# A change to a kernel

A Trainium2 kernel in raw Bass. Each change is traced through the code before it is run; then its result is given, and at the end why.

## The inputs

From the reference program:

~~~python
kernel_name = 'mk_gnn_ffn_d2_gnn_r32_84ba40'
~~~

The reference program's inputs, by name, type and shape:

~~~text
x: float32 [3125, 256]
src: int32 [50000]
dst: int32 [50000]
edge_attr_3: float32 [50000, 3]
edge_weight: float32 [50000]
L0_gnn_weight: float32 [256, 256]
L0_gnn_learnable_diag: float32 [256]
L0_gnn_bias: float32 [256]
L0_ffn_gate_w: float32 [256, 16]
L0_ffn_gate_b: float32 [16]
L0_ffn_w1: float32 [16, 256, 512]
L0_ffn_b1: float32 [16, 512]
L0_ffn_w2: float32 [16, 512, 256]
L0_ffn_b2: float32 [16, 256]
L0_ffn_gamma: float32 [256]
L0_ffn_beta: float32 [256]
L1_gnn_W: float32 [256, 256]
L1_gnn_a_src: float32 [8, 32]
L1_gnn_a_dst: float32 [8, 32]
L1_gnn_edge_W: float32 [256, 3]
L1_gnn_edge_b: float32 [256]
L1_gnn_bias: float32 [256]
L1_ffn_W1: float32 [256, 1024]
L1_ffn_b1: float32 [1024]
L1_ffn_Wg: float32 [1024, 8]
L1_ffn_bg: float32 [8]
L1_ffn_Wd: float32 [8, 1024, 256]
L1_ffn_bd: float32 [8, 256]
~~~

## The kernel

This version passes the check below. Parts that the changes do not touch are left out, as marked.

~~~python
import concourse.bass as bass
from concourse import mybir
from concourse.alu_op_type import AluOpType as ALU
from contextlib import ExitStack, contextmanager
F32 = mybir.dt.float32
I32 = mybir.dt.int32
BF16 = mybir.dt.bfloat16
ACT = mybir.ActivationFunctionType
AX = mybir.AxisListType.X
P = 128
N = 3125
C = 256
KC = C // P
NT = (N + P - 1) // P
NPAD = NT * P
E = 50000
EP, EJ = 125, 400
G = 4
GE = G * P
NG = (E + NT * (GE - 1)) // GE
H, D = 8, 32
# ... lines 22 to 26 left out
EPS = 1e-5
# ... lines 28 to 34 stand in the diff
BIG = 2.0 ** 100
class Chain:
    def __init__(self, eng, sem):
        self.eng, self.sem, self.base, self.n = eng, sem, 0, 0
# ... lines 39 to 42 left out
    def turn(self, i, per):
        self.start, self.per = (self.base + self.n if not hasattr(self, "start") else self.start), per
        self.base, self.n = self.start + i * per, 0
    def end(self, turns):
        assert self.n == self.per, (self.n, self.per)
        self.base, self.n = self.start + turns * self.per, 0
        del self.start
class Pool_:
    def __init__(self, nc, ctx, tag):
        self.nc, self.ctx, self.tag = nc, ctx, tag
    def sb(self, name, shape, dt=F32):
        return self.ctx.enter_context(self.nc.sbuf_tensor(f"{self.tag}_{name}", shape, dt))
    def ps(self, name, shape, dt=F32):
        return self.ctx.enter_context(self.nc.psum_tensor(f"{self.tag}_{name}", shape, dt))
    def sem(self, name):
        sem = self.nc.alloc_semaphore(f"{self.tag}_{name}")
# ... lines 59 to 65 left out
def bc(ap, at, n):
    shape = list(ap.shape)
    ap = ap.unsqueeze(at)
    return ap.broadcast_to(shape[:at] + [n] + shape[at:])
# ... lines 70 to 78 left out
    ip = cst["ip"]
# ... lines 80 to 92 left out
            link(nc.vector.tensor_scalar(cst["ident"][:], cst["iota"][:], ip[:, 0:1], None, ALU.is_equal))
            link(nc.vector.tensor_copy(cst["identb"][:], cst["ident"][:]))
            link(nc.vector.memset(cst["ones"][:], 1.0))
def edge_keys(nc, a, A, cst, ek, rec1, unsorted, dump, x, s_x):
# ... lines 97 to 103 left out
    with nc.Block() as block:
# ... lines 105 to 138 left out
        def _(act):
            S = nc.scalar
            act.wait_ge(s_in, 64)
            S.copy(rec1[:EP, :, 0], src[:EP]).then_inc(s_rec, 1)
            S.copy(rec1[:EP, :, 1], dst[:EP]).then_inc(s_rec, 1)
            S.copy(rec1[:EP, :, 2:5], attr[:EP]).then_inc(s_rec, 1)
            S.copy(rec1[:EP, :, 6], w[:EP]).then_inc(s_rec, 1)
            act.wait_ge(s_rec, 4)
        @block.tensor
# ... lines 148 to 187 stand in the diff
    fill, zero = a.sb("fill", [P, G, 8]), a.sb("zero", [P, G, RW])
    below_ps, total_ps = a.ps("below", [P, 512]), [a.ps(f"total{k}", [P, 512]) for k in range(2)]
    wn, enc, encb, rest = a.sb("wn", [P, KC, 3]), a.sb("enc", [4, C]), a.sb("encb", [4, 3, C], BF16), a.sb("rest", [4, C])
    turned, row_ps = a.ps("turned", [P, 512]), [a.ps(f"row{k}", [P, 512]) for k in range(2)]
    s_chain, s_count, s_sums, s_fill, s_tail, s_rec = (a.sem(m) for m in ("chain", "count", "sums", "fill", "tail", "rec"))
    s_edge, s_over, s_act, s_std, s_wide, s_row, s_seen = (
# ... lines 194 to 196 left out
    with nc.Block() as block:
# ... lines 198 to 234 left out
        def _(dve):
            link, V = Chain(dve, s_chain), nc.vector
            of = [ek[k][:EP] for k in range(2)]
            link(V.tensor_tensor(mask[:EP], bc(of[0], 1, K), bc(cst["iota"][:EP, 0:K], 2, EJ), ALU.is_equal))
# ... lines 239 to 248 left out
            link(V.tensor_copy(w["total"][:], total_ps[0][:, 0:K]))
            link(V.tensor_tensor_scan(first[:], w["total"][:], w["total"][:], 0.0, ALU.add, ALU.max))
            link(V.tensor_tensor(first[:], first[:], w["total"][:], ALU.subtract))
# ... lines 252 to 256 left out
            link(V.tensor_reduce(posf[:EP], seen[:EP].rearrange("p k j -> p j k"), AX, ALU.add))
            V.tensor_copy(rec1[:EP, :, 7], posf[:EP]).then_inc(s_rec, 1)
            dve.wait_ge(s_over, K)
# ... lines 260 to 272 stand in the diff
        def _(pe):
            pe.wait_ge(s_wn, 16)
            for o in range(KC):
                last = nc.tensor.transpose(turned[0:3, o * P:(o + 1) * P], wn[:, o, :], cst["ident"][:])
# ... lines 277 to 279 left out
            nc.tensor.matmul(total_ps[0][:, 0:K], cst["ones"][:EP, :], count[:EP, 0, :], start=True, stop=True).then_inc(s_sums, 1)
            pe.wait_ge(s_count, 2)
# ... lines 282 to 289 stand in the diff
            sp.wait_ge(s_fill, 3)
            sp.dma_start(tab1[E:E + GE].rearrange("(p q) r -> p (q r)", p=P),
# ... lines 292 to 306 left out
def order_edges(nc, a, cst, rec, table, mask, seen, unsorted):
# ... lines 308 to 311 left out
    before, count, total, base = (a.sb(m, [P, NT]) for m in ("before", "count", "total", "base"))
    posf = a.sb("posf", [P, EJ])
    ix = [a.sb(f"ix{s}", [P, B], I32) for s in range(2)]
    rw = [a.sb(f"rw{s}", [P, B, 8]) for s in range(2)]
    below_ps, total_ps = a.ps("below_ps", [P, 512]), a.ps("total_ps", [P, 512])
    s_chain, s_count, s_sums, s_back, s_begin = (a.sem(m) for m in ("chain", "count", "sums", "back", "begin"))
    s_full, s_free = [a.sem(f"full{s}") for s in range(2)], [a.sem(f"free{s}") for s in range(2)]
    with nc.Block() as block:
# ... lines 320 to 331 left out
                    link(V.tensor_tensor(m, bc(digit[:EP], 1, K), bc(cst["iota"][:EP, 0:K], 2, EJ), ALU.is_equal))
# ... lines 333 to 364 left out
                    nc.tensor.matmul(total_ps[:, 0:K], cst["ones"][:EP, :], count[:EP, 0:K], start=True, stop=True).then_inc(s_sums, 1)
# ... lines 366 to 380 left out
        def _(sp):
            with guarded(sp, only_if):
                for d in range(len(digits)):
                    for s in range(2):
                        sp.wait_ge(s_free[s], (d + 1) * turns * 16 * B)
                    if d + 1 < len(digits):
                        sp.dma_start(rec[:EP], table[0:E].rearrange("(p j) r -> p j r", p=EP)).then_inc(s_back, 16)
                        sp.wait_ge(s_back, 16 * (d + 1))
# ... lines 389 to 399 stand in the diff
    spot = a.sb("spot", [P, 2])
# ... lines 401 to 403 left out
    p_m = [a.ps(f"p_m{s}", [P, G, C]) for s in range(2)]
    p_line, p_end = a.ps("p_line", [P, 2 * G * P], BF16), a.ps("p_end", [P, 512])
    p_cnt = p_end[:, P:P + BC]
    (s_chain, s_ix, s_hot, s_turned, s_hott, s_eth, s_mm, s_rw, s_id, s_go, s_fields, s_rcb, s_rct, s_place, s_prep,
     s_line, s_seg, s_back, s_isend, s_cnt, s_penn, s_clear, s_lines) = (a.sem(m) for m in (
         "chain", "ix", "hot", "turned", "hott", "eth", "mm", "rw", "id", "go", "fields", "rcb", "rct", "place", "prep",
         "line", "seg", "back", "isend", "cnt", "penn", "clear", "lines"))
    s_tile, s_free = [a.sem(f"tile{s}") for s in range(8)], [a.sem(f"free{s}") for s in range(RS)]
# ... lines 412 to 418 stand in the diff
    with nc.Block() as block:
# ... lines 420 to 430 stand in the diff
            def store_seg(t):
                w = len(groups(t)) * G * H8
                sp.wait_ge(s_seg, t + 1)
# ... lines 434 to 441 stand in the diff
                    store_seg(g // BG)
                if g % 6 == 5 and g // 6 < E0:
                    e = g // 6
                    sp.dma_start(wts["w1"][:, e], A["L0_ffn_w1"][e].rearrange("(k p) f -> p k f", p=P)).then_inc(s_w1, 16)
# ... lines 446 to 452 stand in the diff
        def _(dve):
            link, V = Chain(dve, s_chain), nc.vector
# ... lines 455 to 464 stand in the diff
                part, spare = low[:, 0:len(gs)], dump[:, 0:len(gs)]
                link(V.tensor_tensor(part, pos, spare, ALU.subtract))
                link(V.tensor_tensor(part, part, real, ALU.mult))
                V.tensor_tensor(ix[:, at, :], part, spare, ALU.add).then_inc(s_ix, 1)
            def attributes(t):
                gs, f = groups(t), fields[t % 2]
# ... lines 471 to 488 left out
                V.tensor_tensor(et[g % ES][:, 0:G * P].rearrange("p (q d) -> p q d", q=G), bc(cst["iota"][:], 1, G),
                                bc(rows[:, g, :, 1], 2, P), ALU.is_equal).then_inc(s_hot, 1)
# ... lines 491 to 513 left out
            link(V.tensor_scalar(spot[:, 0:1], cst["ip"][:], float(ZROW), None, ALU.add))
            link(V.tensor_scalar(spot[:, 1:2], spot[:, 0:1], -1.0, None, ALU.mult))
            records(0)
# ... lines 517 to 525 stand in the diff
                messages(g)
                if g % BG == 2 and t + 1 < NB:
# ... lines 528 to 534 stand in the diff
            T = nc.tensor
            def turn(g):
                t, k, to = g // BG, g % BG, p_hot[g % 2]
# ... lines 538 to 541 left out
                T.transpose(to[:, G * P:(G + 1) * P], rcb[t % 2][:, k * G:(k + 1) * G, :].rearrange("p q f -> p (q f)"),
                            cst["identb"][:]).then_inc(s_rct, 1)
                for q in range(G):
# ... lines 545 to 557 stand in the diff
                pe.wait_ge(s_prep, t + 1)
                if t:
                    pe.wait_ge(s_lines, t)
                T.transpose(p_line[0:w, 0:P], prep[:].rearrange("p c h -> p (c h)")[:, 0:w], cst["identb"][:]).then_inc(s_line, 1)
# ... lines 562 to 567 left out
            def count(t):
                gs = groups(t)
                pe.wait_ge(s_isend, t + 1)
                for g in gs:
                    for q in range(G):
                        c = (g - gs[0]) * G + q
                        last = T.matmul(p_cnt[:, c:c + 1], et[g % ES][:, q * P:(q + 1) * P], isend[:, c * H8:c * H8 + 1],
                                        start=True, stop=True)
# ... lines 576 to 591 stand in the diff
            S = nc.scalar
            def copy_turned(g):
# ... lines 594 to 596 left out
                S.copy(hott[g % 2][:].rearrange("p q d -> p (q d)"), p_hot[g % 2][:, 0:G * P]).then_inc(s_hott, 1)
# ... lines 598 to 613 left out
            def ids(g):
# ... lines 615 to 625 left out
            def copy_ends(t):
# ... lines 627 to 630 left out
                S.copy(isend[:, 0:w], p_end[:, 0:w]).then_inc(s_isend, 1)
# ... lines 632 to 650 stand in the diff
                pool.sem_inc(s_go, 1)
                for q in range(G):
                    nc.gpsimd.indirect_dma_start(
# ... lines 654 to 660 stand in the diff
    hot = [a.sb(f"hot{s}", [P, G, P]) for s in range(2)]
    low = [a.sb(f"low{s}", [P, G]) for s in range(2)]
    part = [a.ps(f"part{s}", [P, 512]) for s in range(2)]
    s_chain, s_hot, s_mm, s_took, s_bias = (a.sem(m) for m in ("chain", "hot", "mm", "took", "bias"))
    s_rows = [a.sem(f"rows{s}") for s in range(RS)]
    with nc.Block() as block:
# ... lines 667 to 680 left out
        def _(dve):
# ... lines 682 to 687 left out
                V.tensor_tensor(hot[g % 2][:], bc(cst["iota"][:], 1, G), bc(low[g % 2][:], 2, P),
                                ALU.is_equal).then_inc(s_hot, 1)
            def take(g):
                b = dve.value_load(gb[0:1, g:g + 1], min_val=0, max_val=NT - 1)
                to = agg[:, bass.ds(b, 1), :].rearrange("p a c -> p (a c)")
# ... lines 693 to 714 left out
HW = H * (D + 1)
HR = C + H
HN = C + H
# ... lines 718 to 749 left out
    def __init__(self, a, tag, per=None):
        self.per = per or TB
# ... lines 752 to 759 left out
        at = self.of(c)
# ... lines 761 to 769 left out
        at = self.of(c)
# ... lines 771 to 773 left out
        at = self.of(c)
# ... lines 775 to 779 left out
    two = range(2)
# ... lines 781 to 787 left out
    s_store = [a.sem(f"store{s}") for s in two]
# ... lines 789 to 912 left out
        top = [a.sb(f"top{r}", [P, NT]) for r in range(ranks)]
# ... lines 914 to 919 left out
                link(V.tensor_scalar(rev[:], cst["iota"][:, 0:K], -1.0, float(K), ALU.mult, ALU.add))
# ... lines 921 to 928 left out
                        link(V.tensor_tensor(eq[:], bc(cst["iota"][:, 0:K], 1, NT), bc(key, 2, K), ALU.is_equal))
# ... lines 930 to 946 left out
def route(nc, a, cst, keys, ranks, K, S, experts, gather_at, scatter_at, first_load=None):
    J = ranks * NT
    mask, room = a.sb("mask", [P, K, J], BF16), a.sb("room", [P, K * max(J, S)])
    seen = room[:, 0:K * J].rearrange("p (k j) -> p k j", j=J)
    cmp = room[0:1, 0:S * K].rearrange("p (s k) -> p s k", k=K)
    before, count, groups, ends, base = (a.sb(m, [P, K]) for m in ("before", "count", "groups", "ends", "base"))
    ti, posf, posi, part = a.sb("ti", [P, K], I32), a.sb("posf", [P, J]), a.sb("posi", [P, J], I32), a.sb("part", [P, J], I32)
# ... lines 954 to 956 left out
    JP = 5
    PARTS = J // JP
    hot, code = ([a.sb(f"{m}{s}", shape, BF16) for s in range(2)] for m, shape in (("hot", [P, JP, P]), ("code", [P, JP, 3, S])))
    at, late = a.sb("at", [P, S]), a.sb("late", [P, S])
    below_ps, total_ps, p_code = a.ps("below", [P, 512]), a.ps("total", [P, 512]), a.ps("p_code", [P, 512])
# ... lines 962 to 976 left out
            link(V.tensor_tensor(mask[:], bc(keys[:], 1, K), bc(cst["iota"][:, 0:K], 2, J), ALU.is_equal))
# ... lines 978 to 1004 left out
                link(V.tensor_tensor(to[:, :, 0, :], bc(cst["iota"][:, 0:S], 1, JP), bc(slot[:, js], 2, S), ALU.is_equal))
                link(V.tensor_tensor(to[:, :, 1, :], to[:, :, 0, :], bc(column[:, js], 2, S), ALU.mult))
                link(V.tensor_scalar(to[:, :, 2, :], to[:, :, 0, :], cst["ip"][:, 0:1], None, ALU.mult))
                V.tensor_tensor(hot[i % 2][:], bc(cst["iota"][:], 1, JP), bc(lane[:, js], 2, P), ALU.is_equal).then_inc(s_hot, 1)
            link(V.tensor_tensor(cmp, bc(cst["iota"][0:1, 0:S], 2, K), bc(ends[0:1], 1, S), ALU.is_ge))
# ... lines 1010 to 1025 left out
            nc.tensor.matmul(total_ps[:, 0:K], cst["ones"][:], count[:], start=True, stop=True).then_inc(s_sums, 1)
# ... lines 1027 to 1032 left out
def run_experts(nc, a, cst, tiles, count, experts, gather_at, scatter_at, rows_table, w1, b1t, FC, w2, b2, func, ytable,
                ready):
    RS = 3
    two, slots = range(2), range(RS)
# ... lines 1037 to 1177 left out
    two = range(2)
# ... lines 1179 to 1420 left out
def hidden1(nc, a, cst, A, x, acc, n, ntab, front):
    w1, w2, b1t, b2b, logits, s_w2 = (front[m] for m in ("w1", "w2", "b1t", "b2b", "logits", "s_w2"))
    two = range(2)
    HS = 4
# ... lines 1425 to 1429 left out
    p_h = [a.ps(f"p_h{s}", [P, 512]) for s in range(HS)]
# ... lines 1431 to 1434 left out
    s_store = a.sem("store")
# ... lines 1436 to 1564 left out
def split(link, V, parts, rest, src):
# ... lines 1566 to 1569 left out
    link(V.tensor_copy(parts[2], rest))
def attention(nc, a, cst, etab, segtab, ewz, ix1, penn, gb, nbucket, hparts, hdram, acc):
# ... lines 1572 to 1579 stand in the diff
    rows = a.sb("rows", [P, RS, G, HR])
    enc = [a.sb(f"enc{s}", [P, G, C]) for s in two]
# ... lines 1582 to 1588 stand in the diff
    msg = [a.sb(f"msg{s}", [P, G, HW]) for s in two]
    p_h = a.ps("p_h", [P, G, C])
    p_z = a.ps("p_z", [P, G, C])
    p_acc = [a.ps(f"p_acc{s}", [P, 512]) for s in two]
    p_adst = a.ps("p_adst", [P, 512])
    p_top = a.ps("p_top", [P, 512])
    p_line, p_back, a_top, a_edge = (p_top[:, k * P:(k + 1) * P] for k in range(4))
    (s_z, s_enc, s_h, s_prod, s_red, s_adst, s_al, s_line, s_chain, s_rb, s_back, s_backc, s_top, s_new, s_fall, s_edge,
     s_dif, s_ex, s_msg, s_wide, s_acc, s_go, s_weight, s_kept, s_total, s_faded) = (a.sem(m) for m in (
         "z", "enc", "h", "prod", "red", "adst", "al", "line", "chain", "rb", "back", "backc", "top", "new", "fall", "edge",
# ... lines 1599 to 1605 stand in the diff
        return hz[g % SE][:, (G + q) * P:(G + q + 1) * P]
# ... lines 1607 to 1613 stand in the diff
                    if t >= 2:
                        sp.wait_ge(s_rb, t - 1)
                    sp.dma_start(seg[t % 2][0:w], segtab[t, 0:w]).then_inc(s_seg[t % 2], 16)
                if g >= SE:
                    sp.wait_ge(s_wide, g - SE + 1)
                    sp.wait_ge(s_edge, (g - SE) // BG + 1)
# ... lines 1620 to 1626 stand in the diff
                for q in range(G):
                    nc.gpsimd.indirect_dma_start(
                        rows[:, g % RS, q, :], None, hdram,
                        bass.IndirectOffsetOnAxis(ap=ix1[:, g, q:q + 1], axis=0)).then_inc(s_rows[g % RS], 16)
        @block.tensor
        def _(pe):
            T = nc.tensor
            def encoders(g):
# ... lines 1635 to 1637 left out
                for i in range(G // 2):
                    last = T.matmul(p_z[:, 2 * i:2 * i + 2, :], hz[g % SE][:, 2 * G * P:ET], ewz[:, 2 * i:2 * i + 2, :],
# ... lines 1640 to 1662 stand in the diff
                w = len(groups(t)) * G * H
                pe.wait_ge(s_al, t + 1)
                T.transpose(p_line[0:w, 0:P], al[t % 2][:].rearrange("p c h -> p (c h)")[:, 0:w],
                            cst["ident"][:]).then_inc(s_line, 1)
            def tops(t):
# ... lines 1668 to 1677 left out
            def edge_tops(t):
                pe.wait_ge(s_new, t + 1)
# ... lines 1680 to 1720 stand in the diff
        def _(act):
# ... lines 1722 to 1727 left out
            def weights(g):
                t, j = g // BG, g % BG
# ... lines 1730 to 1742 stand in the diff
                act.wait_ge(s_back, t + 1)
                S.copy(back[:, 0:w], p_back[:, 0:w]).then_inc(s_backc, 1)
# ... lines 1745 to 1791 stand in the diff
                dve.wait_ge(s_enc, g + 1)
                V.tensor_tensor(e[:], e[:], p_h[:], ALU.mult).then_inc(s_prod, 1)
                dve.wait_ge(s_prod, g + 1)
                V.tensor_reduce(al[t % 2][:, j * G:(j + 1) * G, :].rearrange("p q h -> p (q h)"),
                                e[:].rearrange("p q (h d) -> p (q h) d", h=H), AX, ALU.add).then_inc(s_red, 1)
            def alphas(t):
                gs = groups(t)
                w, at = len(gs) * G, slice(gs[0] % RS, gs[0] % RS + len(gs))
                to = al[t % 2][:, 0:w]
# ... lines 1801 to 1807 left out
            def segments(t):
# ... lines 1809 to 1812 left out
# ... lines 1813 to 1825 stand in the diff
# ... lines 1826 to 1831 left out
            def messages(g):
# ... lines 1833 to 1839 stand in the diff
            def fade(t):
                dve.wait_ge(s_fall, t + 1)
                if t:
# ... lines 1843 to 1854 stand in the diff
                if j == 1 and 0 < t <= NB:
# ... lines 1856 to 1866 stand in the diff
    with ExitStack() as ctx:
        top = Pool_(nc, ctx, "top")
        cst = {n: top.sb(n, [P, P]) for n in ("iota", "lower", "ident", "ones")}
# ... lines 1870 to 1890 stand in the diff
# ... lines 1891 to 1960 left out
~~~

## The check

Each version is built for the chip and then run in the instruction-level simulator with its race detector on. The run must end, and the outputs must be finite and agree with the reference within bounds. A version can fail by a data race, a semaphore race, a deadlock, NaN or inf, wrong values, a read of memory that it has not written, or a refusal by the build. The simulator fills memory that was never written with NaN and refuses most reads of bytes that still belong to an earlier tile. The race detector takes semaphore waits and drains, with what follows from them, as order. Queue order serves between TensorE's matmuls and transposes, except in the row-tile case below; on another engine it does not order a compute instruction's write after an earlier compute instruction's read, whatever the distance. It also counts as data races, when nothing orders them, two engines on one PSUM bank and 32-partition quadrant, reads included; two matmuls from different row tiles of one tiling mode into one bank and quadrant; and two Pool instructions in which different Q7 cores both read or both write the same 16 partitions, the cores being counted from each operand's start partition. A wait on an engine's compute instruction covers its earlier compute instructions. Most reads of SBUF or PSUM bytes last written under another tensor's name are refused, padding included.

## Change 1, to the kernel above

~~~diff
--- before.py
+++ after.py
@@ -28,7 +28,11 @@
 RW = C + 4
 DUMP = E + GE
 BG = 4
-NB = (NG + BG - 1) // BG
+U = 2
+UE = GE // U
+NS = ((E + NT * (UE - 1)) // UE + U - 1) // U
+BU = BG * U
+NB = (NS + BG - 1) // BG
 BC = BG * G
 ET = 2 * G * P + P
 ZROW = NPAD
@@ -148,40 +152,48 @@
         def _(pe):
             pe.wait_ge(s_falls, 1)
             nc.tensor.matmul(falls_ps[0:1, 0:1], cst["ones"][:EP, 0:1], falls[:EP], start=True, stop=True).then_inc(s_sum, 1)
-def window_columns(link, V, cst, total_ps, w, wide):
-    K = NT
-    total, ti, groups, ends, base, cmp, at, start = (
-        w[m] for m in ("total", "ti", "groups", "ends", "base", "cmp", "at", "start"))
-    ip = cst["ip"][:, 0:1]
+def window_columns(link, V, cst, total_ps, w, wide, parts):
+    K, per = NT, GE // parts
+    total, ti, groups, ends, base, cmp, at, start, turn = (
+        w[m] for m in ("total", "ti", "groups", "ends", "base", "cmp", "at", "start", "turn"))
     link(V.tensor_copy(total[:], total_ps[:, 0:K]))
-    link(V.tensor_scalar(ti[:], total[:], float(GE - 1), None, ALU.add))
-    link(V.tensor_scalar(ti[:], ti[:], GE.bit_length() - 1, None, ALU.arith_shift_right))
+    link(V.tensor_scalar(ti[:], total[:], float(per - 1), None, ALU.add))
+    link(V.tensor_scalar(ti[:], ti[:], per.bit_length() - 1, None, ALU.arith_shift_right))
     link(V.tensor_copy(groups[:], ti[:]))
     link(V.tensor_tensor_scan(ends[:], groups[:], groups[:], 0.0, ALU.add, ALU.max))
     link(V.tensor_tensor_scan(base[:], total[:], total[:], 0.0, ALU.add, ALU.max))
     link(V.tensor_tensor(base[:], base[:], total[:], ALU.subtract))
     link(V.tensor_tensor(groups[:], ends[:], groups[:], ALU.subtract))
-    link(V.scalar_tensor_tensor(base[:], groups[:], -float(GE), base[:], ALU.mult, ALU.add))
-    link(V.tensor_scalar(cmp[:], ends[:], ip, None, ALU.is_le))
-    link(V.tensor_reduce(at[:], cmp[:], AX, ALU.add))
-    link(V.tensor_scalar(at[:], at[:], float(K - 1), None, ALU.min))
-    link(V.tensor_scalar(cmp[:], cst["iota"][:, 0:K], at[:, 0:1], None, ALU.is_equal))
-    link(V.tensor_tensor(cmp[:], cmp[:], base[:], ALU.mult))
-    link(V.tensor_reduce(start[:], cmp[:], AX, ALU.add))
-    link(V.scalar_tensor_tensor(start[:], ip, float(GE), start[:], ALU.mult, ALU.add))
-    link(V.tensor_scalar(wide[:, 0, :], cst["ones"][:], at[:, 0:1], None, ALU.mult))
-    return V.tensor_scalar(wide[:, 1, :], cst["ones"][:], start[:, 0:1], None, ALU.mult)
-def window_rows(link, V, row_ps, bucket, starti, gb):
-    link(V.tensor_copy(gb, row_ps[0:1, 0:NG]))
-    link(V.tensor_scalar(starti, row_ps[0:1, P:P + NG], float(E), None, ALU.min))
-    link(V.tensor_scalar(bucket[:], row_ps[:, 0:NG], -float(P), None, ALU.mult))
+    link(V.scalar_tensor_tensor(base[:], groups[:], -float(per), base[:], ALU.mult, ALU.add))
+    for h in range(parts):
+        link(V.tensor_scalar(turn[:], cst["ip"][:], float(parts), float(h), ALU.mult, ALU.add))
+        link(V.tensor_scalar(cmp[:], ends[:], turn[:, 0:1], None, ALU.is_le))
+        link(V.tensor_reduce(at[:], cmp[:], AX, ALU.add))
+        link(V.tensor_scalar(at[:], at[:], float(K - 1), None, ALU.min))
+        link(V.tensor_scalar(cmp[:], cst["iota"][:, 0:K], at[:, 0:1], None, ALU.is_equal))
+        link(V.tensor_tensor(cmp[:], cmp[:], base[:], ALU.mult))
+        link(V.tensor_reduce(start[:], cmp[:], AX, ALU.add))
+        link(V.scalar_tensor_tensor(start[:], turn[:], float(per), start[:], ALU.mult, ALU.add))
+        link(V.tensor_scalar(wide[:, 2 * h, :], cst["ones"][:], at[:, 0:1], None, ALU.mult))
+        last = V.tensor_scalar(wide[:, 2 * h + 1, :], cst["ones"][:], start[:, 0:1], None, ALU.mult)
+        if h + 1 < parts:
+            link(last)
+    return last
+def window_rows(link, V, row_ps, bucket, starti, gb, parts):
+    n = bucket.shape[-1] // parts
+    for h in range(parts):
+        at, to = slice(2 * h * P, 2 * h * P + n), slice(h * n, (h + 1) * n)
+        link(V.tensor_copy(gb[0:1, to], row_ps[0:1, at]))
+        link(V.tensor_scalar(starti[:, to], row_ps[32:33, (2 * h + 1) * P:(2 * h + 1) * P + n], float(E), None, ALU.min))
+        link(V.tensor_scalar(bucket[:, to], row_ps[:, at], -float(P), None, ALU.mult))
 def plan_edges(nc, a, A, cst, ek, rec1, tab1, mtab, mask, seen, buckets, starts, gbs, ewz, x, s_x, mean, scale):
     K = NT
     count, before = a.sb("count", [P, 2, K]), a.sb("before", [P, K])
     posf = a.sb("posf", [P, EJ])
     w = {m: a.sb(m, [P, K], I32 if m == "ti" else F32) for m in ("total", "ti", "groups", "ends", "base")}
-    w["cmp"], w["at"], w["start"] = a.sb("cmp", [P, K]), a.sb("at", [P, 1]), a.sb("start", [P, 1])
-    wide = [a.sb(f"wide{k}", [P, 2, P]) for k in range(2)]
+    w["cmp"], w["at"], w["start"], w["turn"] = a.sb("cmp", [P, K]), a.sb("at", [P, 1]), a.sb("start", [P, 1]), a.sb("turn", [P, 1])
+    parts, slots = (1, U), (NG, NS)
+    wide = [a.sb(f"wide{k}", [P, 2 * parts[k], P]) for k in range(2)]
     edge, over, counted, junk = a.sb("edge", [P, K]), a.sb("over", [P, K + 1]), a.sb("counted", [P, EJ]), a.sb("junk", [P, C])
     square, eps = a.sb("square", [P, NT]), a.sb("eps", [P, 1])
     first = a.sb("first", [P, K])
@@ -260,13 +272,13 @@
             link(V.memset(over[:EP, K:K + 1], -float(EJ)))
             link(V.tensor_tensor(count[:EP, 1, :], over[:EP, 0:K], over[:EP, 1:K + 1], ALU.subtract))
             V.tensor_scalar(count[:EP, 1, :], count[:EP, 1, :], 0.5, None, ALU.mult).then_inc(s_count, 1)
-            window_columns(link, V, cst, total_ps[0], w, wide[0]).then_inc(s_wide, 1)
+            window_columns(link, V, cst, total_ps[0], w, wide[0], parts[0]).then_inc(s_wide, 1)
             dve.wait_ge(s_sums, 2)
             dve.wait_ge(s_wide, 1)
-            window_columns(link, V, cst, total_ps[1], w, wide[1]).then_inc(s_wide, 1)
+            window_columns(link, V, cst, total_ps[1], w, wide[1], parts[1]).then_inc(s_wide, 1)
             for k in range(2):
                 dve.wait_ge(s_row, k + 1)
-                window_rows(link, V, row_ps[k], buckets[k], starts[k][:], gbs[k][:])
+                window_rows(link, V, row_ps[k], buckets[k][:], starts[k], gbs[k][0:1, :], parts[k])
             dve.wait_ge(s_std, 1)
             link(V.reciprocal(scale[:], scale[:]))
         @block.tensor
@@ -282,8 +294,9 @@
             nc.tensor.matmul(total_ps[1][:, 0:K], cst["ones"][:EP, :], count[:EP, 1, :], start=True, stop=True).then_inc(s_sums, 1)
             for k in range(2):
                 pe.wait_ge(s_wide, k + 1)
-                for m in range(2):
-                    last = nc.tensor.transpose(row_ps[k][:, m * P:m * P + NG], wide[k][0:NG, m, :], cst["ident"][0:NG, 0:NG])
+                n = slots[k]
+                for m in range(2 * parts[k]):
+                    last = nc.tensor.transpose(row_ps[k][:, m * P:m * P + n], wide[k][0:n, m, :], cst["ident"][0:n, 0:n])
                 last.then_inc(s_row, 1)
         @block.sync
         def _(sp):
@@ -389,11 +402,11 @@
 def message_rows(nc, a, A, cst, n, tab1, starti, nbucket, gb, dump, mtab, etab, segtab, ix1, penn, wts, s_w1, s_wts):
     H8 = H
     RS, ES = 4, 8
-    sorted1 = a.sb("sorted1", [P, NG, G * 8])
+    sorted1 = a.sb("sorted1", [P, NS, G * 8])
     et = [a.sb(f"et{s}", [P, ET], BF16) for s in range(ES)]
     hott = [a.sb(f"hott{s}", [P, G, P]) for s in range(2)]
     rw = [a.sb(f"rw{s}", [P, G, RW]) for s in range(RS)]
-    ix, low = a.sb("ix", [P, NG, G], I32), a.sb("low", [P, BG, G])
+    ix, low = a.sb("ix", [P, NS, G], I32), a.sb("low", [P, BG, G])
     fields, left = [a.sb(f"fields{s}", [P, BC, PF], BF16) for s in range(2)], a.sb("left", [P, BC, 3])
     rcb = [a.sb(f"rcb{s}", [P, BC, 32], BF16) for s in range(2)]
     prep = a.sb("prep", [P, BC, H8], BF16)
@@ -412,7 +425,7 @@
     s_store, s_segst = [a.sem(f"store{s}") for s in range(ES)], [a.sem(f"segst{s}") for s in range(2)]
     rows = sorted1[:].rearrange("p g (q r) -> p g q r", r=8)
     def groups(t):
-        return range(t * BG, min(t * BG + BG, NG))
+        return range(t * BG, min(t * BG + BG, NS))
     def flat(t):
         at = groups(t)
         return sorted1[:, at[0]:at[-1] + 1, :].rearrange("p g (q r) -> p (g q) r", r=8)
@@ -420,11 +433,12 @@
         @block.sync
         def _(sp):
             def load(g):
-                at = sp.value_load(starti[0:1, g:g + 1], min_val=0, max_val=E)
                 if g >= 8:
-                    sp.wait_ge(s_tile[g % 8], 16 * (g // 8))
-                sp.dma_start(sorted1[:, g, :], tab1[bass.ds(at, GE), :].rearrange("(p q) r -> p (q r)",
-                                                                                 p=P)).then_inc(s_tile[g % 8], 16)
+                    sp.wait_ge(s_tile[g % 8], 16 * U * (g // 8))
+                for h in range(U):
+                    at = sp.value_load(starti[0:1, h * NS + g:h * NS + g + 1], min_val=0, max_val=E)
+                    sp.dma_start(sorted1[:, g, h * G // U * 8:(h + 1) * G // U * 8],
+                                 tab1[bass.ds(at, UE), :].rearrange("(p q) r -> p (q r)", p=P)).then_inc(s_tile[g % 8], 16)
             def store(g):
                 sp.wait_ge(s_eth, g + 1)
                 sp.dma_start(etab[g], et[g % ES][:]).then_inc(s_store[g % ES], 16)
@@ -434,8 +448,8 @@
                 sp.dma_start(segtab[t, 0:w], seg[t % 2][0:w]).then_inc(s_segst[t % 2], 16)
             for g in range(12):
                 load(g)
-            for g in range(NG):
-                if g + 12 < NG:
+            for g in range(NS):
+                if g + 12 < NS:
                     load(g + 12)
                 store(g)
                 if g % BG == 3:
@@ -446,7 +460,7 @@
             small_weights(sp, A, wts, s_wts)
             store_seg(NB - 1)
             for k in range(ES):
-                sp.wait_ge(s_store[k], 16 * ((NG - k + ES - 1) // ES))
+                sp.wait_ge(s_store[k], 16 * ((NS - k + ES - 1) // ES))
             for k in range(2):
                 sp.wait_ge(s_segst[k], 16 * ((NB - k + 1) // 2))
         @block.vector
@@ -455,10 +469,12 @@
             def records(t):
                 gs = groups(t)
                 for g in gs:
-                    dve.wait_ge(s_tile[g % 8], 16 * (g // 8 + 1))
+                    dve.wait_ge(s_tile[g % 8], 16 * U * (g // 8 + 1))
                 at = slice(gs[0], gs[-1] + 1)
                 place, real, pos = rows[:, at, :, 1], rows[:, at, :, 5], rows[:, at, :, 7]
-                V.tensor_tensor(place, place, bc(nbucket[:, at], 2, G), ALU.add).then_inc(s_place, 1)
+                halves = place.rearrange("p g (h q) -> p g h q", h=U)
+                moved = nbucket[:].rearrange("p (h g) -> p g h", h=U)[:, at]
+                V.tensor_tensor(halves, halves, bc(moved, 3, G // U), ALU.add).then_inc(s_place, 1)
                 dve.wait_ge(s_place, t + 1)
                 link(V.scalar_tensor_tensor(real, place, 0.0, real, ALU.is_ge, ALU.mult))
                 link(V.scalar_tensor_tensor(real, place, float(P), real, ALU.is_lt, ALU.mult))
@@ -517,9 +533,9 @@
             attributes(0)
             hots(0)
             hots(1)
-            for g in range(NG):
+            for g in range(NS):
                 t = g // BG
-                if g + 2 < NG:
+                if g + 2 < NS:
                     if (g + 2) % BG == 0:
                         records(t + 1)
                     hots(g + 2)
@@ -528,7 +544,7 @@
                     attributes(t + 1)
                 if g % BG == 1:
                     segments(t)
-                if g % BG == 3 or g == NG - 1:
+                if g % BG == 3 or g == NS - 1:
                     counts(t)
         @block.tensor
         def _(pe):
@@ -545,13 +561,15 @@
                     last = T.transpose(to[:, q * P:(q + 1) * P], et[g % ES][:, q * P:(q + 1) * P], cst["identb"][:])
                 last.then_inc(s_turned, 1)
             def products(g):
-                b = pe.value_load(gb[0:1, g:g + 1], min_val=0, max_val=NT - 1)
-                node = n[:, bass.ds(b, 1), :].rearrange("p a c -> p (a c)")
+                nodes = []
+                for h in range(U):
+                    b = pe.value_load(gb[0:1, h * NS + g:h * NS + g + 1], min_val=0, max_val=NT - 1)
+                    nodes.append(n[:, bass.ds(b, 1), :].rearrange("p a c -> p (a c)"))
                 pe.wait_ge(s_hott, g + 1)
                 if g >= 2:
                     pe.wait_ge(s_rw, g - 1)
                 for q in range(G):
-                    last = T.matmul(p_m[g % 2][:, q, :], hott[g % 2][:, q, :], node, start=True, stop=True)
+                    last = T.matmul(p_m[g % 2][:, q, :], hott[g % 2][:, q, :], nodes[q * U // G], start=True, stop=True)
                 last.then_inc(s_mm, 1)
             def turn_places(t):
                 w = len(groups(t)) * G * H8
@@ -576,16 +594,16 @@
                 last.then_inc(s_cnt, 1)
             turn(0)
             turn(1)
-            for g in range(NG):
+            for g in range(NS):
                 t = g // BG
                 products(g)
-                if g + 2 < NG:
+                if g + 2 < NS:
                     turn(g + 2)
                 if g % BG == 0:
                     turn_places(t)
                 if g % BG == 1:
                     turn_ends(t)
-                if g % BG == 3 or g == NG - 1:
+                if g % BG == 3 or g == NS - 1:
                     count(t)
         @block.scalar
         def _(act):
@@ -632,19 +650,19 @@
             replicate(0)
             copy_turned(0)
             copy_turned(1)
-            for g in range(NG):
+            for g in range(NS):
                 ids(g)
-                if (g + 2) % BG == 0 and g + 2 < NG:
+                if (g + 2) % BG == 0 and g + 2 < NS:
                     replicate((g + 2) // BG)
-                if g + 2 < NG:
+                if g + 2 < NS:
                     copy_turned(g + 2)
                 if g % BG == 0:
                     copy_places(g // BG)
-                if g % BG == 2 or (g == NG - 1 and g % BG < 2):
+                if g % BG == 2 or (g == NS - 1 and g % BG < 2):
                     copy_ends(g // BG)
         @block.gpsimd
         def _(pool):
-            for g in range(NG):
+            for g in range(NS):
                 pool.wait_ge(s_ix, g // BG + 1)
                 pool.wait_ge(s_id, g + 1)
                 pool.wait_ge(s_rw, g + 1)
@@ -654,7 +672,7 @@
                         mtab, bass.IndirectOffsetOnAxis(ap=ix[:, g, q:q + 1], axis=0),
                         rw[g % RS][:, q, :], None).then_inc(s_free[g % RS], 16)
             for s in range(RS):
-                pool.wait_ge(s_free[s], 16 * G * ((NG - s + RS - 1) // RS))
+                pool.wait_ge(s_free[s], 16 * G * ((NS - s + RS - 1) // RS))
 def message_sums(nc, a, cst, mtab, starti, nbucket, gb, agg, x, wts, s_wts):
     RS = 6
     rows = [a.sb(f"rows{s}", [P, G, RW]) for s in range(RS)]
@@ -1572,8 +1590,8 @@
     RS, SE = 12, 10
     two = range(2)
     LAG = 7
-    apart = a.sb("apart", [P, NB, BG, BG + 1], BF16)
-    tops, spread = a.sb("tops", [P, BG + 1, H], BF16), a.sb("spread", [P, BG, H, BG + 1])
+    ids, other = a.sb("ids", [P, U * NS + 1]), a.sb("other", [P, BU, BU + 1], BF16)
+    tops, spread = a.sb("tops", [P, BU + 1, H], BF16), a.sb("spread", [P, BU, H, BU + 1], BF16)
     hz = [a.sb(f"hz{s}", [P, ET], BF16) for s in range(SE)]
     seg = [a.sb(f"seg{s}", [P, 2, P], BF16) for s in two]
     hot = [a.sb(f"hot{s}", [P, G, P]) for s in two]
@@ -1582,7 +1600,7 @@
     al = [a.sb(f"al{s}", [P, BC, H]) for s in two]
     run, back = a.sb("run", [P, P]), a.sb("back", [P, P], BF16)
     cand = a.sb("cand", [P, BC, H])
-    ntop = [a.sb(f"ntop{s}", [P, BG, H], BF16) for s in two]
+    ntop = [a.sb(f"ntop{s}", [P, BU, H], BF16) for s in two]
     fall = [a.sb(f"fall{s}", [P, H]) for s in two]
     total, faded = a.sb("total", [P, HW]), a.sb("faded", [P, HW])
     ex = [a.sb(f"ex{s}", [P, BC, H]) for s in two]
@@ -1599,7 +1617,7 @@
          "dif", "ex", "msg", "wide", "acc", "go", "weight", "kept", "total", "faded"))
     s_rows, s_hz, s_seg = ([a.sem(f"{m}{s}") for s in range(k)] for m, k in (("rows", RS), ("hz", SE), ("seg", 2)))
     def groups(t):
-        return range(t * BG, min(t * BG + BG, NG))
+        return range(t * BG, min(t * BG + BG, NS))
     def hot_of(g, q):
         return hz[g % SE][:, q * P:(q + 1) * P]
     def hott_of(g, q):
@@ -1607,7 +1625,7 @@
     with nc.Block() as block:
         @block.sync
         def _(sp):
-            for g in range(NG):
+            for g in range(NS):
                 t = g // BG
                 if g % BG == 0:
                     w = len(groups(t)) * G * H
@@ -1620,7 +1638,7 @@
                 sp.dma_start(hz[g % SE][:], etab[g]).then_inc(s_hz[g % SE], 16)
         @block.gpsimd
         def _(pool):
-            for g in range(NG):
+            for g in range(NS):
                 if g >= RS:
                     pool.wait_ge(s_msg, g - RS + 1)
                     pool.sem_inc(s_go, 1)
@@ -1640,23 +1658,25 @@
                                     start=True, stop=True)
                 last.then_inc(s_z, 1)
             def destinations(g):
-                b = pe.value_load(gb[0:1, g:g + 1], min_val=0, max_val=NT - 1)
-                node = hparts[:, bass.ds(b, 1), :, :].rearrange("p a k c -> p (a k) c")
+                nodes = []
+                for h in range(U):
+                    b = pe.value_load(gb[0:1, h * NS + g:h * NS + g + 1], min_val=0, max_val=NT - 1)
+                    nodes.append(hparts[:, bass.ds(b, 1), :, :].rearrange("p a k c -> p (a k) c"))
+                    held[U * g + h] = b
                 if g:
                     pe.wait_ge(s_prod, g)
                 for q in range(G):
                     for k in range(3):
-                        last = T.matmul(p_h[:, q, :], hott_of(g, q), node[:, k, H:HN], start=(k == 0), stop=(k == 2))
+                        last = T.matmul(p_h[:, q, :], hott_of(g, q), nodes[q * U // G][:, k, H:HN], start=(k == 0), stop=(k == 2))
                 last.then_inc(s_h, 1)
-                held[g] = b
-                return node
-            def offsets(g, node):
+                return nodes
+            def offsets(g, nodes):
                 if g >= BG:
                     pe.wait_ge(s_al, g // BG)
                 for q in range(G):
                     c = g % BG * G + q
                     for k in range(3):
-                        last = T.matmul(p_adst[:, c * H:(c + 1) * H], hott_of(g, q), node[:, k, 0:H],
+                        last = T.matmul(p_adst[:, c * H:(c + 1) * H], hott_of(g, q), nodes[q * U // G][:, k, 0:H],
                                         start=(k == 0), stop=(k == 2))
                 last.then_inc(s_adst, 1)
             def line(t):
@@ -1680,41 +1700,46 @@
                 for g in groups(t):
                     for q in range(G):
                         c = g % BG * G + q
-                        last = T.matmul(a_edge[:, c * H:(c + 1) * H], hott_of(g, q), ntop[t % 2][:, g % BG, :],
+                        last = T.matmul(a_edge[:, c * H:(c + 1) * H], hott_of(g, q), ntop[t % 2][:, g % BG * U + q * U // G, :],
                                         start=True, stop=True)
                 last.then_inc(s_edge, 1)
-            def sums(g, b):
-                t, j = g // BG, g % BG
+            def sums(g):
                 pe.wait_ge(s_msg, g + 1)
                 pe.wait_ge(s_wide, g + 1)
                 pe.wait_ge(s_weight, g + 1)
-                if g >= 2:
-                    pe.wait_ge(s_kept, g - 1)
+                if g:
+                    pe.wait_ge(s_kept, U * g)
                 for q in range(G):
-                    T.matmul(p_acc[g % 2][:, 0:HW], hot[g % 2][:, q, :], msg[g % 2][:, q, :], start=(q == 0), stop=False)
-                if j == 0:
-                    pe.wait_ge(s_faded, t + 1)
-                    past = faded[:]
+                    T.matmul(p_acc[q * U // G][:, 0:HW], hot[g % 2][:, q, :], msg[g % 2][:, q, :],
+                             start=(q * U % G == 0), stop=False)
+                past(U * g)
+            def past(u):
+                if u % BU == 0:
+                    pe.wait_ge(s_faded, u // BU + 1)
+                    old = faded[:]
                 else:
-                    pe.wait_ge(s_kept, g)
-                    past = acc[:, bass.ds(b, 1), :].rearrange("p a c -> p (a c)")
-                T.matmul(p_acc[g % 2][:, 0:HW], cst["ident"][:], past, start=False, stop=True).then_inc(s_acc, 1)
+                    pe.wait_ge(s_kept, u)
+                    old = acc[:, bass.ds(held.pop(u), 1), :].rearrange("p a c -> p (a c)")
+                T.matmul(p_acc[u % U][:, 0:HW], cst["ident"][:], old, start=False, stop=True).then_inc(s_acc, 1)
             held = {}
             encoders(0)
-            node = destinations(0)
-            for s in range(NG + LAG + 3):
+            nodes = destinations(0)
+            for s in range(NS + LAG + 3):
                 t, j = s // BG, s % BG
                 if j == 0 and 0 < t <= NB:
                     line(t - 1)
-                if s < NG:
-                    offsets(s, node)
-                if s + 1 < NG:
+                if s < NS:
+                    offsets(s, nodes)
+                if s + 1 < NS:
                     encoders(s + 1)
-                    node = destinations(s + 1)
+                if 0 <= s - LAG - 1 < NS:
+                    past(U * (s - LAG - 1) + 1)
+                if s + 1 < NS:
+                    nodes = destinations(s + 1)
                 if j == 0 and 0 < t <= NB:
                     tops(t - 1)
-                if 0 <= s - LAG < NG:
-                    sums(s - LAG, held.pop(s - LAG))
+                if 0 <= s - LAG < NS:
+                    sums(s - LAG)
                 if j == 1 and 0 < t <= NB:
                     edge_tops(t - 1)
         @block.scalar
@@ -1730,13 +1755,13 @@
                 if j == 0:
                     act.wait_ge(s_ex, t + 1)
                 if g >= 2:
-                    act.wait_ge(s_acc, g - 1)
+                    act.wait_ge(s_acc, U * (g - 2) + 1)
                 S.copy(msg[g % 2][:].rearrange("p q (h d) -> p q h d", d=D + 1)[:, :, :, D:D + 1],
                        ex[t % 2][:, j * G:(j + 1) * G, :].unsqueeze(3)).then_inc(s_weight, 1)
             def widen(g):
                 act.wait_ge(s_hz[g % SE], 16 * (g // SE + 1))
                 if g >= 2:
-                    act.wait_ge(s_acc, g - 1)
+                    act.wait_ge(s_acc, U * (g - 2) + 1)
                 S.copy(hot[g % 2][:], hz[g % SE][:, 0:G * P].rearrange("p (q d) -> p q d", q=G)).then_inc(s_wide, 1)
             def copy_back(t):
                 w = len(groups(t)) * G * H
@@ -1745,47 +1770,45 @@
             def falls(t):
                 act.wait_ge(s_new, t + 1)
                 S.activation(fall[t % 2][:], fall[t % 2][:], ACT.Exp).then_inc(s_fall, 1)
-            def keep_total(g):
-                b = act.value_load(gb[0:1, g:g + 1], min_val=0, max_val=NT - 1)
-                act.wait_ge(s_acc, g + 1)
-                S.copy(acc[:, bass.ds(b, 1), :].rearrange("p a c -> p (a c)"), p_acc[g % 2][:, 0:HW]).then_inc(s_kept, 1)
-                if g % BG == BG - 1:
-                    S.copy(total[:], p_acc[g % 2][:, 0:HW]).then_inc(s_total, 1)
+            def keep_total(u):
+                g, h = u // U, u % U
+                b = act.value_load(gb[0:1, h * NS + g:h * NS + g + 1], min_val=0, max_val=NT - 1)
+                act.wait_ge(s_acc, u + 1)
+                if u % BU == BU - 1:
+                    S.copy(total[:], p_acc[h][:, 0:HW]).then_inc(s_total, 1)
+                S.copy(acc[:, bass.ds(b, 1), :].rearrange("p a c -> p (a c)"), p_acc[h][:, 0:HW]).then_inc(s_kept, 1)
             def exponents(t):
                 w = len(groups(t)) * G
                 act.wait_ge(s_dif, t + 1)
                 S.activation(ex[t % 2][:, 0:w], al[t % 2][:, 0:w], ACT.Exp).then_inc(s_ex, 1)
             encodings(0)
             widen(0)
-            for s in range(NG + LAG + 3):
+            for s in range(NS + LAG + 3):
                 t, j = s // BG, s % BG
-                if 0 <= s - LAG < NG:
+                if 0 <= s - LAG < NS:
                     weights(s - LAG)
-                if 0 <= s - LAG - 1 < NG:
-                    keep_total(s - LAG - 1)
-                if s + 1 < NG:
+                if 0 <= s - LAG - 1 < NS:
+                    keep_total(U * (s - LAG - 1))
+                if s + 1 < NS:
                     encodings(s + 1)
+                if 0 <= s - LAG - 1 < NS:
+                    keep_total(U * (s - LAG - 1) + 1)
                 if j == 0 and 0 < t <= NB:
                     copy_back(t - 1)
                 if j == 1 and 0 < t <= NB:
                     falls(t - 1)
                 if j == 2 and 0 < t <= NB:
                     exponents(t - 1)
-                if 0 < s - LAG + 1 < NG:
+                if 0 < s - LAG + 1 < NS:
                     widen(s - LAG + 1)
-            act.wait_ge(s_kept, NG)
+            act.wait_ge(s_kept, U * NS)
         @block.vector
         def _(dve):
             link, V = Chain(dve, s_chain), nc.vector
-            def same_windows():
-                ids = msg[1][:].rearrange("p q c -> p (q c)")
-                known = ids[:, 1:NB * BG + 1].rearrange("p (t j) -> p t j", j=BG)
-                past = ids[:, 0:NB * BG].rearrange("p (t j) -> p t j", j=BG)
-                link(V.memset(ids[:, 0:NB * BG + 1], 1.0))
-                link(V.tensor_copy(ids[:, 1:NG + 1], nbucket[:]))
-                link(V.tensor_tensor(apart[:, :, :, 0], known, past[:, :, 0:1].broadcast_to([P, NB, BG]), ALU.is_equal))
-                link(V.tensor_tensor(apart[:, :, :, 1:BG + 1], bc(known, 2, BG), bc(known, 3, BG), ALU.is_equal))
-                link(V.tensor_scalar(apart[:], apart[:], -1.0, BIG, ALU.add, ALU.mult))
+            def windows():
+                link(V.memset(ids[:, 0:1], 1.0))
+                link(V.tensor_copy(ids[:, 1:U * NS + 1].rearrange("p (g h) -> p g h", h=U),
+                                   nbucket[:].rearrange("p (h g) -> p g h", h=U)))
             def products(g):
                 t, j, e = g // BG, g % BG, enc[g % 2]
                 dve.wait_ge(s_h, g + 1)
@@ -1813,13 +1836,17 @@
                 V.tensor_tensor(run[0:w], run[0:w], seg[t % 2][0:w, 1, :], ALU.mult).then_inc(s_rb, 1)
             def maxima(t):
                 gs = groups(t)
-                n, w = len(gs), len(gs) * G
+                n, w = U * len(gs), len(gs) * G
+                own = ids[:, U * gs[0] + 1:U * gs[0] + 1 + n]
+                link(V.tensor_tensor(other[:, 0:n, 0:n + 1], bc(own, 2, n + 1), bc(ids[:, U * gs[0]:U * gs[0] + n + 1], 1, n),
+                                     ALU.not_equal))
+                link(V.tensor_scalar(other[:, 0:n, 0:n + 1], other[:, 0:n, 0:n + 1], -BIG, None, ALU.mult))
                 dve.wait_ge(s_top, t + 1)
                 link(V.tensor_tensor(cand[:, 0:w], a_top[:, 0:w * H].rearrange("p (c h) -> p c h", h=H),
                                      bc(penn[:, t * BC:t * BC + w], 2, H), ALU.add))
-                link(V.tensor_reduce(tops[:, 1:n + 1, :], cand[:, 0:w].rearrange("p (g q) h -> p g h q", q=G), AX, ALU.max))
-                link(V.tensor_tensor(spread[:, 0:n, :, 0:n + 1], bc(tops[:, 0:n + 1, :].rearrange("p i h -> p h i"), 1, n),
-                                     bc(apart[:, t, 0:n, 0:n + 1], 2, H), ALU.add))
+                link(V.tensor_reduce(tops[:, 1:n + 1, :], cand[:, 0:w].rearrange("p (g q) h -> p g h q", q=G // U), AX, ALU.max))
+                link(V.tensor_tensor(spread[:, 0:n, :, 0:n + 1], bc(other[:, 0:n, 0:n + 1], 2, H),
+                                     bc(tops[:, 0:n + 1, :].rearrange("p i h -> p h i"), 1, n), ALU.add))
                 link(V.tensor_reduce(ntop[t % 2][:, 0:n, :], spread[:, 0:n, :, 0:n + 1], AX, ALU.max))
                 link(V.tensor_tensor(fall[t % 2][:], spread[:, 0, :, 0], ntop[t % 2][:, 0, :], ALU.subtract))
                 V.tensor_copy(tops[:, 0, :], ntop[t % 2][:, n - 1, :]).then_inc(s_new, 1)
@@ -1833,7 +1860,7 @@
                 t, j = g // BG, g % BG
                 dve.wait_ge(s_ex, t + 1)
                 if g >= 2:
-                    dve.wait_ge(s_acc, g - 1)
+                    dve.wait_ge(s_acc, U * (g - 2) + 1)
                 V.tensor_tensor(msg[g % 2][:].rearrange("p q (h d) -> p q h d", d=D + 1)[:, :, :, 0:D],
                                 rows[:, g % RS, :, 0:C].rearrange("p q (h d) -> p q h d", d=D),
                                 bc(ex[t % 2][:, j * G:(j + 1) * G, :], 3, D), ALU.mult).then_inc(s_msg, 1)
@@ -1843,12 +1870,12 @@
                     dve.wait_ge(s_total, t)
                 V.tensor_tensor(faded[:].rearrange("p (h d) -> p h d", d=D + 1), total[:].rearrange("p (h d) -> p h d", d=D + 1),
                                 bc(fall[t % 2][:], 2, D + 1), ALU.mult).then_inc(s_faded, 1)
-            same_windows()
+            windows()
             link(V.memset(tops[:, 0, :], -BIG))
             link(V.memset(total[:], 0.0))
-            for s in range(NG + LAG + 3):
+            for s in range(NS + LAG + 3):
                 t, j = s // BG, s % BG
-                if s < NG:
+                if s < NS:
                     products(s)
                 if j == 0 and 0 < t <= NB:
                     segments(t - 1)
@@ -1856,11 +1883,11 @@
                     maxima(t - 1)
                 if j == 2 and 0 < t <= NB:
                     differences(t - 1)
-                if 0 <= s - LAG < NG:
+                if 0 <= s - LAG < NS:
                     messages(s - LAG)
-                if 0 <= s - LAG < NG and (s - LAG) % BG == 0:
+                if 0 <= s - LAG < NS and (s - LAG) % BG == 0:
                     fade((s - LAG) // BG)
-                if s < NG and (j == BG - 1 or s == NG - 1):
+                if s < NS and (j == BG - 1 or s == NS - 1):
                     alphas(t)
 def build(nc, A, out):
     spent.clear()
@@ -1870,21 +1897,21 @@
         cst["identb"], cst["ip"] = top.sb("identb", [P, P], BF16), top.sb("ip", [P, 1])
         with ExitStack() as c1:
             constants(nc, Pool_(nc, c1, "const"), cst)
-        gb = [top.sb(f"gb{k}", [1, NG], I32) for k in range(2)]
-        ix1, penn = top.sb("ix1", [P, NG, G], I32), top.sb("penn", [P, NG * G])
+        gb = [top.sb(f"gb{k}", [33, n], I32) for k, n in enumerate((NG, U * NS))]
+        ix1, penn = top.sb("ix1", [P, NS, G], I32), top.sb("penn", [P, NS * G])
         ewz = top.sb("ewz", [P, G, C], BF16)
         s_x = top.sem("x_in")
         tab1 = nc.dram_tensor("tab1", (E + GE, 8), F32, kind="Internal").ap()
         mtab = nc.dram_tensor("mtab", (DUMP + 4 * GE, RW), F32, kind="Internal").ap()
         ntab = nc.dram_tensor("ntab", (NPAD, C), F32, kind="Internal").ap()
         hdram = nc.dram_tensor("hdram", (NPAD + P, HR), F32, kind="Internal").ap()
-        etab = nc.dram_tensor("etab", (NG, P, ET), BF16, kind="Internal").ap()
+        etab = nc.dram_tensor("etab", (NS, P, ET), BF16, kind="Internal").ap()
         segtab = nc.dram_tensor("segtab", (NB, P, 2, P), BF16, kind="Internal").ap()
         x = top.sb("x", [P, NT, C])
         with ExitStack() as cx:
             b = Pool_(nc, cx, "plan")
-            starts = [b.sb(f"start{k}", [1, NG], I32) for k in range(2)]
-            buckets = [b.sb(f"bucket{k}", [P, NG]) for k in range(2)]
+            starts = [places[32:33, :] for places in gb]
+            buckets = [b.sb(f"bucket{k}", [P, n]) for k, n in enumerate((NG, U * NS))]
             dump = b.sb("dump", [P, 4, G])
             mean, scale = b.sb("mean", [P, NT]), b.sb("scale", [P, NT])
             with ExitStack() as c2:
~~~

### Trace

**Step 1. The diff, in order.**
- Constants: U, UE, NS, BU are new; NB now comes from NS.
- `window_columns`: takes `parts`, adds scratch `turn`, fills `wide` with 2·parts planes.
- `window_rows`: takes `parts`; reads `row_ps` at partitions 0, 32 and all.
- `plan_edges`: `wide[1]` has four planes; PE does 2·parts transposes into `row_ps[k]`.
- `message_rows`: NG becomes NS; two loads per group, `s_tile` counts 32; `records` adds a per-half bucket; `products` uses two nodes.
- `attention`: `ids`, `other`, bf16 `spread`, larger `tops`/`ntop`; PE `destinations`, `offsets`, `edge_tops`, `sums`, new `past`; `s_acc` and `s_kept` count units; ACT `keep_total(u)`; DVE `windows`, `maxima`.
- `build`: `gb` is [33, n], `starts` is row 32 of it; tables sized by NS.

**Step 2. Constants.** NT=25, GE=512, NG=62775//512=122. UE=256; 56375//256=220; NS=221//2=110; 220 units; NB=28. The last batch holds g=108,109, two groups, like the old tail (122=30·4+2). The needed half windows are at most floor(56375/256)=220, so U·NS=220 suffices.

**Step 3. Window columns.** Partition p, part h gives `turn`=2p+h, hence unit 2g+h at column h·NS+g. `start` = 256·turn + base. Is scratch reused too early? Each write is linked, and at h=0 `link(last)` closes the read of `start` before h=1. Between the two calls `dve.wait_ge(s_wide, 1)` covers the first call's last read. Surplus units clamp to bucket 24 and have start ≥ E, clipped to E.

**Step 4. PSUM rows.** Transposes for k=1 go to columns 0, 128, 256, 384, each 110 wide: the end is 494 ≤ 512, within one bank. Input `wide[k][0:110, m, :]` gives output on 128 partitions, so partition 32 is written before `row_ps[32:33, ...]` is read. The output `starti` also sits on partition 32, `gb` on 0; the dtype is int32 in SBUF. Rows 1 to 31 of `gb` stay unwritten; the printed loads use row 0 or row 32 only. All 220 columns of each are written by h=0 and h=1. Some of the loads inside `message_sums` are left out.

**Step 5. Loads.** `h * G // U * 8` gives 0:16 and 16:32; the source is 256 rows as [128, 16]. The highest row is E+256 ≤ E+GE. Can a shared semaphore mislead? The Trainium skill's DMA page warns of two in-flight DMAs filling one count. g and g+8 share one: load(8) waits for 32, both DMAs of g=0 in full; DVE for g=0 waits for 32. Load(8) has not begun before 32 is reached, so no partial count passes. At g=109, DVE waits for 32·14 and the slot (109%8=5) has had g=5,13,…,109, 14 loads. The counts agree.

**Step 6. `records`.** `halves` is [P,g,2,2]; `moved` is [P,g,2] broadcast to the same shape. Three free dimensions also occur in the message multiply. Columns 0,1 take bucket 2g, columns 2,3 take 2g+1, matching `nodes[q * U // G]` (0,0,1,1). Edges beyond the bucket fall outside 0..127 and lose `real`. Each column stays ascending in p, because edge p·2+q rises with p.

**Step 7. Weight loads.** With g<110, `g % 6 == 5` fires 18 times, before 20. E0 is in a left-out part; only E0 above 18 would miss loads.

**Step 8. `maxima`.** `ids[0]`=1, `ids[u+1]` = unit u's negative bucket. For t=0, n=8, `own`=ids[1:9], compared with ids[0:9]: column 0 is the previous unit, the others the batch itself. `other` becomes 0 or -BIG. For t=27, gs[0]=108, n=4, ids[216:221], the last element of 221. `tops` reduces q=2 over 16 chunks to 8 units, and `edge_tops` picks (g%4)·2+q//2, at most 7 < 8. Does bf16 `spread` lose values? `tops` is already bf16, so adding 0 is exact, and -BIG plus a small value stays about -BIG. The first column at t=0 is -2^101, finite. `fall` is then hugely negative and exp gives 0.

**Step 9. Moved wait.** `other` is written before `s_top`. Its earlier reader, the `spread` add, was linked. `tops[:, 0]` comes from the unlinked copy with `s_new`; its next read is after `s_top`≥t+2, and PE reaches `tops(t+1)` only past `edge_tops(t)`, which waits `s_new`≥t+1. Ordered.

**Step 10. PE accumulation.** `sums(g)`: q=0 starts `p_acc[0]`, q=2 starts `p_acc[1]` (4%4=0). These are separate full banks, so neither clears the other's bits. `p_acc[1]` stays open until `past(2g+1)` a step later; nothing else writes that bank. The PSUM total is 2+2+2+1+1=8 banks.

**Step 11. Deadlock question, first trips.** g=0 at s=7: `past(0)` waits `s_faded`≥1, then s_acc=1. ACT at s=8: `keep_total(0)` gives kept=1. PE at s=8: encoders(9), `past(1)` waits kept≥1, s_acc=2. ACT then runs encodings(9) and `keep_total(1)`, kept=2. PE `sums(1)` waits kept≥2 and proceeds.

**Step 12. Batch boundary.** t=1: DVE at s=11 runs products(11), messages(4), fade(1), which waits `s_total`≥1. That comes from `keep_total(7)`, ACT step 11, after s_acc≥8 from `past(7)`, PE step 11, after kept≥7 from `keep_total(6)`. PE is before destinations(12), which needs products(11), already done ahead of the fade. ACT's weights(4) needs exponents(0), at s=6 or rather exponents(1) at s=10 for batch 1; both precede. No cycle appears. The last unit is 219 at s=118, inside range(120), and `s_kept` reaches 220.

**Step 13. Buffer reuse.** `msg[g%2]` and `hot[g%2]` wait `s_acc`≥2(g-2)+1, raised by `past(2(g-2))`, issued after all four matmuls that read them. PE completes in order, so this covers them. `total` is copied before `acc`, so `s_kept` covers both PSUM reads before the bank is rewritten. `faded` is overwritten only after s_total, which implies s_acc≥8t, past its reader. `acc` is read in `past(u)` after `s_kept`≥u and rewritten after s_acc≥u+1.

**Step 14. Registers.** `held` may carry 9 groups, 18 PE values, and entries with u%8==0 are never popped (28 in all). Whether the builder frees by last use is not printed and the Trainium skill does not say; the unused entries have no instruction reading them later.

**Step 15. Space.** In bytes per partition, attention loses 1240+640 and gains 884+144+1152, plus 64 each for `tops` and two `ntop`: about 0.5 KiB. `message_rows` shrinks by over 1.5 KiB. The full total cannot be formed.

**Step 16. Weighing.** No fault was followed to a failure. The riskiest new access is the delayed `past(U * g + 1)` on open bank `p_acc[1]`, closed by `pe.wait_ge(s_kept, U * g)` in `sums` and `pe.wait_ge(s_kept, u)` in `past`. The residual risks are PE register pressure, the unseen E0, and space. The forecast is a pass.

Verdict before the run: it passes the check (chance of passing: 77 in 100).

### Result

The version passed the check.

## Why change 1 passed

A near version failed with a data race:

~~~text
PsumBankConflict: PSUM bank conflict (core 0): PE WRITE(att_p_acc1) and the earlier Activation READ(att_p_acc1) both use PSUM bank 5, partitions 0-31, and nothing orders them: the earlier instruction is Activation instruction #1094 and engine PE is only synchronized with Activation instructions through #1093.
Prior Instruction I-46922 : ACT TensorCopy out=[dt.float32@att_total_set:[[264, 128], [1, 264]]] in=[dt.float32@att_p_acc1_set:[[512, 128], [1, 264]]]  update:S[att_total]++1
[cut]
~~~

From that version to this one:

~~~diff
--- before.py
+++ after.py
@@ -1775,7 +1775,7 @@
                 b = act.value_load(gb[0:1, h * NS + g:h * NS + g + 1], min_val=0, max_val=NT - 1)
                 act.wait_ge(s_acc, u + 1)
-                S.copy(acc[:, bass.ds(b, 1), :].rearrange("p a c -> p (a c)"), p_acc[h][:, 0:HW]).then_inc(s_kept, 1)
                 if u % BU == BU - 1:
                     S.copy(total[:], p_acc[h][:, 0:HW]).then_inc(s_total, 1)
+                S.copy(acc[:, bass.ds(b, 1), :].rearrange("p a c -> p (a c)"), p_acc[h][:, 0:HW]).then_inc(s_kept, 1)
             def exponents(t):
                 w = len(groups(t)) * G
~~~

The easiest place to break was the reuse of `p_acc[1]` at a batch boundary. `keep_total(7)` reads that bank twice, once into `total` and once into `acc`. Of the waits in `sums(4)`, the only one that covers either of those reads is `s_kept` at 8, since `weights(4)` and `widen(4)` come earlier in ACT's order; its q=2 matmul then starts a new group in the same bank. `past(8)`, with its wait on `s_faded`, comes after those matmuls and cannot protect them.

In this version `S.copy(total[:], p_acc[h][:, 0:HW])` precedes the `acc` copy that raises `s_kept`. By the check's rule, a wait on an engine's compute instruction covers its earlier compute instructions, so `pe.wait_ge(s_kept, U * g)` covers both reads.

The near version had the two copies the other way round. Its message names the read of `att_p_acc1` into `att_total` as Activation #1094, with PE synchronized only through #1093. By the printed order #1093 is likely the `acc` copy.

The kernel before the change also raised `s_kept` first. There `p_acc[1]`, read at g=3, was next written at g=5, after PE had passed `s_faded` at g=4, and `s_faded` follows `s_total`. With both banks used in every group that cover is gone. The PSUM page calls a TensorE write beside a ScalarE read of one bank and quadrant a collision.

On a chip. No chip run of this version is shown, and a pass in the simulator leaves that open.

The trace in hindsight. The forecast was right. Step 13 decided it: "`total` is copied before `acc`, so `s_kept` covers both PSUM reads" is the order whose reversal the near run reports as a race. Step 16 names the two `s_kept` waits; they suffice only with that order.

Step 12 is false where it says "The last unit is 219 at s=118": unit 219 belongs to g=109, and both `past(219)` and `keep_total(219)` run when s - LAG - 1 = 109, so s=117. It is still inside range(120), and `s_kept` does reach 220.

The pass settles, for the build and simulator, the doubts of steps 7, 14 and 15 on E0, register pressure and space, which rested on left-out lines or unprinted builder behaviour.

To carry over. When a change makes a PSUM bank be rewritten sooner, list every read of that bank and check that the waits before the next TensorE write cover all of them, above all a second, conditional read that a later wait used to cover.
